# A change to a kernel

A Trainium2 kernel in raw Bass for eight cores. Each change is traced through the code before it is run; then its result is given, and at the end why.

## The inputs

From the reference program:

~~~python
kernel_name = 'mk_seq_postln_d2_jaxref_1024_09e852'
~~~

The reference program's inputs, by name, type and shape, before any split over the cores:

~~~text
L0_attn_x: float32 [8, 2048, 1024]
L0_attn_wq: float32 [1024, 256]
L0_attn_bq: float32 [256]
L0_attn_wqc: float32 [256, 896]
L0_attn_bqc: float32 [896]
L0_attn_wqr: float32 [1024, 128]
L0_attn_bqr: float32 [128]
L0_attn_wkv: float32 [1024, 256]
L0_attn_bkv: float32 [256]
L0_attn_wkr: float32 [1024, 128]
L0_attn_bkr: float32 [128]
L0_attn_wkc: float32 [256, 896]
L0_attn_bkc: float32 [896]
L0_attn_wv: float32 [256, 1024]
L0_attn_bv: float32 [1024]
L0_attn_wo: float32 [1024, 1024]
L0_attn_bo: float32 [1024]
L0_ffn_Wg: float32 [1024, 32]
L0_ffn_W1: float32 [32, 1024, 512]
L0_ffn_W2: float32 [32, 512, 1024]
L0_ffn_W3: float32 [32, 1024, 512]
L0_ffn_Ws1: float32 [1024, 1024]
L0_ffn_Ws2: float32 [1024, 1024]
L0_ffn_Ws3: float32 [1024, 1024]
L1_attn_wq: float32 [64, 1024]
L1_attn_wk: float32 [64, 1024]
L1_attn_wv: float32 [64, 1024]
L1_attn_wo: float32 [1024, 64]
L1_ffn_w_gate: int32 [3072, 1024]
L1_ffn_w_up: int32 [3072, 1024]
L1_ffn_w_down: int32 [1024, 3072]
~~~

## The kernel

This version passes the check below. Parts that the changes do not touch are left out, as marked.

~~~python
import math
import numpy as np
import ml_dtypes
import concourse.bass as bass
import concourse.mybir as mybir
from concourse.bass import IndirectOffsetOnAxis
from concourse.bass_utils import run_bass_kernel_spmd
F32 = mybir.dt.float32
BF16 = mybir.dt.bfloat16
I32 = mybir.dt.int32
U32 = mybir.dt.uint32
U8 = mybir.dt.uint8
AF = mybir.ActivationFunctionType
ALU = mybir.AluOpType
AX = mybir.AxisListType
S = 2048
D = 1024
NCH = 4
EXP = 32
CAP = 384
NBLK = EXP * 3
INVQ = 1.0 / 127.0
LNEPS = 1e-5
BIG = 1 << 20
RSQRT_MAGIC = float(0x5F3759DF)
UNITS = [(c, dd) for c in range(NCH) for dd in range(8)]
FIRST = [0]
for _c, _dd in UNITS:
    FIRST.append(FIRST[-1] + 4 * (_c + 1))
NSTEP = FIRST[-1]
STEP = []
# ... lines 32 to 34 left out
MASKED = [0]
for _u, _c, _dd, _kb in STEP:
    MASKED.append(MASKED[-1] + (_kb >= 4 * _c))
DIRECT = tuple(e for e in range(EXP) if e % 4 != 3)
STAGED = tuple(e for e in range(EXP) if e not in DIRECT)
CASTS = [("sh", 0), ("sh", 1)] + [("ex", e) for e in STAGED]
SWI = [(0, 0), (0, 1), (1, 0), (1, 1)] + [(2 + e, None) for e in range(EXP)] \
    + [(34, 2), (34, 3), (35, 2), (35, 3)] + [(36 + f, c) for f in range(6) for c in range(NCH)]
HSLOT = {u: i % 2 for i, u in enumerate(SWI)}
BANK = {"b0": 0, "b1": 1, "b2": 2, "b3": 3, "b4": 4, "b5": 5, "f6": 6, "f7": 7,
        "p0": 0, "p1": 2, "d4": 4, "d5": 5}
def source(p):
    if p < 2:
        return "sh", p
    if p < 34:
        e = p - 2
        return ("direct", e) if e in DIRECT else ("ex", e)
    if p < 36:
        return "sh", p - 34
    return "ffn", p - 36
def weights_ready(p):
    if source(p)[0] == "direct":
        n = 2 if p >= 5 else 6
        return [("wd", p, i) for i in range(n)]
    return [("wl", p)]
LOADED = {}
_sum = {}
for _p in range(42):
# ... lines 63 to 65 left out
    _sum[_q] = (_a + 64, _b + 32) if _kind == "direct" else (_a + 16, _b + 16)
    LOADED[_p] = ("w13_" + _q,) + _sum[_q] + ("w2_" + _q,)
def row_load(i):
    return ("yl", i // 2, i % 2)
def norm_one(tiles):
    a, b, c, d = tiles
    q = a // 4
    out = []
    for t in tiles:
        out += [("op", t, 0), ("oa", t, 0), ("op", t, 1), ("oa", t, 1)]
    out += [("L1", q), ("L2", a), ("L3", a)]
    for t in tiles:
        out += [("tp", t, 0), ("te", t, 0), ("tp", t, 1)]
        if t < d:
# ... lines 80 to 85 left out
def attention_plan():
    extra = {}
    def put(pos, item):
        extra.setdefault(int(pos), []).append(item)
# ... lines 90 to 107 left out
    for c in range(3):
        items = norm_one([4 * c + t for t in range(4)])
        begin = FIRST[8 * (c + 1)] + 10
        end = NSTEP + 9 if c == 2 else FIRST[8 * (c + 2)] - 4
        for i, it in enumerate(items):
            put(begin + (end - begin) * i / len(items), it)
            if it == ("op", 7, 1):
                put(begin + (end - begin) * i / len(items), ("ly", 3))
    return extra
def build_sequence():
    seq = []
    for c in range(NCH):
        seq += [("A", c, m) for m in range(3)]
        if c:
            seq.append(("G7", c - 1))
        seq += [("A", c, m) for m in range(3, 6)]
        if c + 2 < NCH:
            seq.append(("lx", c + 2))
        if c == 1:
            seq += [("lwo",), ("cast", 0)]
        if c >= 2:
            seq.append(("B", c - 2))
        if c:
            seq += [("SQ", c - 1, i) for i in range(3)]
        seq += [("V", c, j) for j in range(8)]
        for i in range(16):
            if c and i < 13:
                seq.append(("SQ", c - 1, i + 3))
            if i < 14:
                seq.append(("C", c, i))
            if c:
                seq.append(("N", c - 1, i))
            if c and i == 8:
                seq.append(("NX", c - 1, 0))
        if c:
            seq.append(("NX", c - 1, 1))
        seq.append(("RP", c))
        if c:
            seq.append(("NM", c - 1))
    seq += [("G7", 3), ("ly", 0), ("cast", 1), ("ly", 1), ("ly", 2)]
    extra = attention_plan()
    for g in range(NSTEP + 12):
        if g < NSTEP:
            seq.append(("S", g))
        if 2 <= g < NSTEP + 2:
            seq.append(("X", g - 2))
        if g == NSTEP + 1:
            seq += [("wl", 0), ("lt", 0), ("lt", 1), ("wl", 1)]
        seq += extra.get(g, [])
    late = norm_one([12, 13, 14, 15])
    first = [it for it in late if it[0] in ("op", "oa", "L1")]
    rest = [it for it in late if it[0] not in ("op", "oa", "L1")]
    seq += first + [("lt", 2)] + weights_ready(2)
    swi = []
    units = SWI[:4]
    for i, (p, c) in enumerate(units):
        for m in range(4):
            swi.append(("gu", p, c, m))
            if i:
                q, b = units[i - 1]
                swi += [("dn", q, b, 2 * m), ("dn", q, b, 2 * m + 1)]
                if m == 3 and b == 1:
                    swi += weights_ready(q + 3)
            take = 5
            swi += rest[:take]
            del rest[:take]
            if (i, m) == (2, 0):
                swi += rest
                rest = []
                swi.append(("lt", 3))
            if (i, m) == (2, 2):
                swi += [("tabs",)] + [("gt", b) for b in range(4)]
            if i == 3 and m >= 1:
                swi.append(("tr", m - 1))
    seq += swi
    for e in range(EXP):
        for m in range(4):
            seq.append(("eg", e, m))
            if (e, m) == (0, 0):
                seq += [("gt", b) for b in range(4, 11)]
            if e == 0:
                seq += [("dn", 1, 1, 2 * m), ("dn", 1, 1, 2 * m + 1)]
                if m == 3:
                    seq += weights_ready(4)
            elif m < 3:
                seq += [("ed", e - 1, 2 * m), ("ed", e - 1, 2 * m + 1), ("sc", 3 * (e - 1) + m)]
            if e + 1 < EXP and m < 3:
                b = 3 * (e + 1) + m
                seq.append(("tr", b))
                if b + 8 < NBLK:
                    seq.append(("gt", b + 8))
            if e and m == 2:
                seq += weights_ready(e + 4)
            if source(e + 3)[0] == "direct" and e >= 2 and m < 2:
                seq += [("wd", e + 3, 2 * m + 2), ("wd", e + 3, 2 * m + 3)]
    units = SWI[36:40]
    for i, (p, c) in enumerate(units):
        for m in range(4):
            seq.append(("gu", p, c, m))
            if i == 0:
                if m < 3:
                    seq += [("ed", 31, 2 * m), ("ed", 31, 2 * m + 1), ("sc", 93 + m)]
                    if m == 2:
                        seq.append(("wl", 36))
                else:
                    seq += [("wl1",), ("yl", 0, 0), ("yl", 0, 1), ("yl", 1, 0)]
            else:
                q, b = units[i - 1]
                seq += [("dn", q, b, 2 * m), ("dn", q, b, 2 * m + 1)]
                if m == 3 and b == 3 and q == 34:
                    seq.append(("wl", 37))
                for tt in {(1, 2): (0, 1), (1, 3): (2, 3)}.get((i, m), (m + 4,) if i == 2 else ()):
                    for hh in range(2):
                        seq += [("cb", tt, hh), row_load(2 * tt + hh + 3)]
                if q == 35:
                    seq += [row_load(16 + 2 * m + 3), row_load(16 + 2 * m + 4)]
                if i == 1 and m == 3 or i == 2 and m == 3:
                    seq.append(("MS", 2, i - 1, 0, 4))
                if i >= 2:
                    seq += [("M2", 4 * (i - 2) + m), ("t2", 4 * (i - 2) + m)]
                if i == 3:
                    seq.append(("kv", m))
    seq.append(("MS", 2, 2, 0, 4))
    for t in range(4):
        for hh in range(2):
            seq.append(("dn", 35, 3, 2 * t + hh))
            if 2 * (12 + t) + hh + 3 < 32:
                seq.append(row_load(2 * (12 + t) + hh + 3))
        seq += [("M2", 8 + t), ("t2", 8 + t), ("kv", 4 + t)]
    seq += [("wl", 38), ("MS", 2, 3, 0, 4), ("Q", 0), ("M2", 12), ("Q", 1), ("kv", 8), ("t2", 12),
            ("M2", 13), ("kv", 9), ("t2", 13), ("M2", 14), ("kv", 10), ("kv", 11), ("Q", 2), ("t2", 14),
            ("M2", 15), ("kv", 12), ("kv", 13), ("t2", 15), ("kv", 14), ("kv", 15), ("Q", 3), ("en",)]
    def third(c):
        return [("cx", c)] + [("ou", 4 * c + t, hf) for t in range(4) for hf in range(2)] \
            + [("MS", 3, c, 0, 4)]
    def back(c):
        return [it for t in range(4) for it in (("N2", 4 * c + t), ("t3", 4 * c + t))]
    seq += third(0) + back(0)
    units = SWI[40:]
    for i, (p, c) in enumerate(units):
        pieces = third(c + 1) + back(c + 1) if p == 36 and c < 3 else []
        for m in range(4):
            seq.append(("gu", p, c, m))
            seq += pieces[5 * m:5 * m + 5 if m < 3 else None]
            if i:
                q, b = units[i - 1]
                seq += [("dn", q, b, 2 * m), ("dn", q, b, 2 * m + 1)]
                if q == 41 and m == 3:
                    seq += [("MS", 4, b, 0, 4)] + [("Z", 4 * b + t) for t in range(4)]
                if m == 3 and b == 3 and q + 3 < 42:
                    seq.append(("wl", q + 3))
    for t in range(4):
        seq += [("dn", 41, 3, 2 * t), ("dn", 41, 3, 2 * t + 1)]
        if t == 1:
            seq += [("MS", 4, 3, 0, 2), ("Z", 12), ("Z", 13)]
        if t > 1:
            seq += [("MS", 4, 3, t, t + 1), ("Z", 12 + t)]
    return seq
SEQ = build_sequence()
class SelfSem:
    def __init__(self, eng, handle):
        self.eng = eng
        self.handle = handle
        self.n = 0
    def mark(self, instr):
        self.n += 1
        return instr.then_inc(self.handle, 1)
    def wait(self):
        self.eng.wait_ge(self.handle, self.n)
class Kern:
    def __init__(self):
        nc = bass.Bass("TRN2", target_bir_lowering=False)
        self.nc = nc
        self.sems = {}
        self.filled = {}
        self.taken = {}
        self.done = {}
        d = {}
        def din(name, shape, dt=F32):
            d[name] = nc.dram_tensor(name, shape, dt, kind="ExternalInput").ap()
        def dmid(name, shape, dt):
            return nc.dram_tensor(name, shape, dt, kind="Internal").ap()
# ... lines 290 to 311 left out
        self.out_d = nc.dram_tensor("y_out", [S, D], F32, kind="ExternalOutput").ap()
        def sb(name, shape, dt):
            return nc.alloc_sbuf_tensor(name, shape, dt).ap()
        self.psum = nc.alloc_psum_tensor("psum", [128, 4096], F32).ap()
# ... lines 316 to 345 left out
        self.scr = sb("scratch", [128, 206336], U8)
        self.memory()
    def at(self, off, elems, dt):
        size = 2 if dt == BF16 else 4
        return self.scr[:, off:off + elems * size].bitcast(dt)
    def memory(self):
# ... lines 352 to 358 left out
        self.xt = [h(23552 + 8192 * i, 4096).rearrange("p (k n) -> p k n", k=8) for i in range(2)]
        self.lat = {"kv": h(39936, 1024).rearrange("p (k n) -> p k n", k=2),
                    "q": h(41984, 1024).rearrange("p (k n) -> p k n", k=2)}
        self.bv_b = f(44032, 1024)
# ... lines 363 to 371 left out
        self.E = [h(180224 + 2048 * i, 1024).rearrange("p (i n) -> p i n", i=2) for i in range(3)]
        self.cx = [f(186368 + 2048 * i, 512) for i in range(2)]
        self.rb = [f(190464 + 2048 * i, 512) for i in range(2)]
        self.xb = [h(194560 + 2048 * i, 1024) for i in range(2)]
# ... lines 376 to 381 left out
        self.ones8 = f(205824, 128)[0:8, :]
        self.xT = h(81920, 16 * 1024).rearrange("p (t k n) -> p t k n", t=16, k=8)
        w13 = (114688, 139264, 65536)
        w2 = (131072, 155648, 163840)
        self.w13f = [h(o, 8192) for o in w13]
        self.w2f = [h(o, 4096) for o in w2]
        self.w13 = [w.rearrange("p (g k n) -> p g k n", g=2, k=8) for w in self.w13f]
        self.w2 = [w.rearrange("p (k n) -> p k n", k=4) for w in self.w2f]
        self.h = [h(172032 + 4096 * i, 2048).rearrange("p (k n) -> p k n", k=4) for i in range(2)]
# ... lines 391 to 399 left out
        self.l1wo = h(199680, 1024)[0:64, :]
        self.kv = h(201728, 2048).rearrange("p (t n) -> p t n", t=16)
        self.Q = h(180224, 2048)[0:64, :].rearrange("p (c n) -> p c n", c=4)
        self.l1c = h(184320, 2048)[0:64, :].rearrange("p (c n) -> p c n", c=4)
        self.en = h(188416, 64)[0:64, :]
    def __getitem__(self, name):
        if name not in self.sems:
            self.sems[name] = self.nc.alloc_semaphore(name=name)
        return self.sems[name]
    def bank(self, slot, n=1):
        b = BANK[slot]
        return self.psum[:, b * 512:(b + n) * 512]
    def take(self, slot, key):
        n = self.taken.get(slot, 0)
        self.taken[slot] = n + 1
        self.filled[key] = (slot, n + 1)
        return n, self["free_" + slot], self["full_" + slot]
    def stat(self, tt):
        o, r = 80 * (tt // 4 % 2), tt % 4
        s = self.st
        return s[:, o + 12 * r:o + 12 * r + 12], s[:, o + 68 + r:o + 69 + r], s[:, o + 72 + r:o + 73 + r]
    def use(self, key):
        slot, n = self.filled[key]
        return self["full_" + slot], n, self["free_" + slot], slot
def swi_last(p):
    if 2 <= p < 34:
        return ("ed", p - 2, 5)
    return ("dn", p, 1 if p < 2 else 3, 7)
def combined(i):
    tt, hf = i // 2, i % 2
    return ("cb", tt, hf) if tt < 8 else ("dn", 35, tt // 4, 2 * (tt % 4) + hf)
def fslot(i):
    return "f6" if i % 2 == 0 else "f7"
def norm_slot(tt, i):
    return "f7" if tt < 12 else fslot(i)
def context_bank(K, u, i):
    b = 4 + (2 * u + i) % 3
    return K.psum[:, b * 512:(b + 1) * 512]
# ... lines 438 to 443 left out
    slot = "b%d" % ((28 * c + m) % 6)
    n, free, full = K.take(slot, ("A", c, m))
# ... lines 446 to 448 left out
        mm = t.matmul(K.bank(slot), K.wA[:, m, k, :], x[:, k, :], start=(k == 0), stop=(k == 7))
    mm.then_inc(full, 1)
def pe_value(K, t, c, j):
    tt, hf = j // 2, j % 2
    if c == 0 and j == 0:
        t.wait_ge(K["wv"], 16)
    if j == 0:
        full, n, evacuated, slot = K.use(("A", c, 1))
        t.wait_ge(evacuated, n)
    slot = "b%d" % ((28 * c + 6 + j) % 6)
    n, free, full = K.take(slot, ("V", c, j))
# ... lines 460 to 462 left out
        mm = t.matmul(K.bank(slot), K.lat["kv"][:, k, tt * 128:(tt + 1) * 128],
                      K.wv[:, k, hf * 512:(hf + 1) * 512], start=(k == 0), stop=(k == 1))
    mm.then_inc(full, 1)
def pe_content(K, t, c, i):
# ... lines 467 to 471 left out
    if i == 7:
        full, n, evacuated, slot = K.use(("A", c, 3))
        t.wait_ge(evacuated, n)
    slot = "b%d" % ((28 * c + 14 + i) % 6)
    n, free, full = K.take(slot, ("C", c, i))
# ... lines 477 to 480 left out
        mm = t.matmul(K.bank(slot), K.wc[nm][:, k, m * 128:(m + 1) * 128], src[:, k, :],
                      start=(k == 0), stop=(k == 1))
    mm.then_inc(full, 1)
def pe_norms(K, t, c, i):
    slot = "f6" if i < 8 and c < 3 else "f7"
    if i % 8 == 0:
        n, free, full = K.take(slot, ("N", c, i // 8))
# ... lines 488 to 493 left out
    mm = t.matmul(K.bank(slot)[0:8, :], K.sel[:, dd * 8:(dd + 1) * 8], K.sq[i % 4],
                  start=(dd == 0), stop=(dd == 7))
    if dd == 7:
        mm.then_inc(K["full_" + slot], 1)
    else:
        mm.then_inc(K["sqmm"], 1)
def pe_bound(K, t, c):
    slot = "f6" if c < 2 else "f7"
    n, free, full = K.take(slot, ("B", c))
    t.wait_ge(free, n)
    t.wait_ge(K["diag"], c + 1)
    t.matmul(K.bank(slot)[:, 0:8], K.ones8, K.diag8, start=True, stop=True).then_inc(full, 1)
# ... lines 506 to 517 left out
        mm = t.matmul(ps[:, i, 128 * j:512],
                      K.k[po:po + 64, kb // 4, dd, (kb % 4) * 128:(kb % 4 + 1) * 128],
                      K.q[po:po + 64, c, dd, 128 * j:512], start=True, stop=True)
    mm.then_inc(K["score"], 1)
def pe_head(K, t, g, i):
    u, c, dd, kb = STEP[g]
    j = max(kb - 4 * c, 0)
    return t.matmul(context_bank(K, u, i)[:, 128 * j:512], K.v[:, kb, dd, 64 * i:64 * i + 128],
                    K.E[g % 3][:, i, 128 * j:512], start=(kb == 0), stop=(kb == 4 * c + 3))
# ... lines 527 to 552 left out
    slot = norm_slot(tt, hf)
    n, free, full = K.take(slot, ("op", tt, hf))
    t.wait_ge(free, n)
    for k in range(8):
        mm = t.matmul(K.bank(slot), K.q[:, c, k, r * 128:(r + 1) * 128],
                      K.wo[:, k, hf * 512:(hf + 1) * 512], start=(k == 0), stop=(k == 7))
    mm.then_inc(full, 1)
def pe_transpose32(K, t, tt, hf):
    slot = norm_slot(tt, hf)
    n, free, full = K.take(slot, ("tp", tt, hf))
    t.wait_ge(free, n)
    if hf == 0:
        t.wait_ge(K["yn1"], tt + 1)
    for j in range(4):
        k = 4 * hf + j
        mm = t.transpose(K.bank(slot)[:, j * 128:(j + 1) * 128], K.y[:, tt, k * 128:(k + 1) * 128],
                         K.identf)
    mm.then_inc(full, 1)
def pe_router(K, t, tt):
    slot = norm_slot(tt, tt)
    n, free, full = K.take(slot, ("rt", tt))
    t.wait_ge(free, n)
    for hf in range(2):
        f, m, evacuated, s = K.use(("tp", tt, hf))
        t.wait_ge(evacuated, m)
    for k in range(8):
        mm = t.matmul(K.bank(slot)[:, 0:32], K.xtf[:, k, :], K.wg[:, k * 32:(k + 1) * 32],
                      start=(k == 0), stop=(k == 7))
    mm.then_inc(full, 1)
def pe_prefix(K, t, c):
    slot = norm_slot(4 * c, 0)
    n, free, full = K.take(slot, ("pf", c))
    t.wait_ge(free, n)
    t.wait_ge(K["M"], c + 1)
    for r in range(4):
        o = K.bank(slot)[:, r * 32:(r + 1) * 32]
        mm = t.matmul(o, K.upper, K.M[:, r * 32:(r + 1) * 32], start=True, stop=False)
        for s in range(r):
            mm = t.matmul(o, K.allone, K.M[:, s * 32:(s + 1) * 32], start=False, stop=False)
        mm = t.matmul(o, K.allone, K.mrun, start=False, stop=True)
    mm.then_inc(full, 1)
def act_proj(K, a, c, m):
    full, n, free, slot = K.use(("A", c, m))
# ... lines 596 to 607 left out
def act_content(K, a, c, i):
    nm, m = ("k", i) if i < 7 else ("q", i - 7)
    full, n, free, slot = K.use(("C", c, i))
    a.wait_ge(full, n)
    dst = K.k[:, c, m, :] if nm == "k" else K.q[:, c, m, :]
    b = K.bkc if nm == "k" else K.bqc
    a.activation(dst, K.bank(slot), AF.Gelu, bias=b[:, m:m + 1]).then_inc(free, 1)
def act_rope_gelu(K, a, c):
    a.wait_ge(K["roped"], 2 * c + 2)
    a.activation(K.q[:, c, 7, :], K.rope["q"], AF.Gelu).then_inc(K["g7"], 1)
    a.activation(K.k[:, c, 7, :], K.rope["k"], AF.Gelu).then_inc(K["g7"], 1)
def act_exp(K, a, g):
    u, c, dd, kb = STEP[g]
    a.wait_ge(K["score"], g + 1)
    if dd == 0 and kb == 0:
        full, n, copied, slot = K.use(("B", c))
        a.wait_ge(copied, n)
    if g >= 3:
        a.wait_ge(K["ctx"], g - 2)
    j = max(kb - 4 * c, 0)
    ps = K.psum[:, (g % 2) * 1024:(g % 2 + 1) * 1024].rearrange("p (i n) -> p i n", i=2)
    a.activation(K.E[g % 3][:, :, 128 * j:512], ps[:, :, 128 * j:512], AF.Exp,
                 bias=K.negmb[:, c * 8 + dd:c * 8 + dd + 1], scale=0.125).then_inc(K["exp"], 1)
# ... lines 631 to 644 left out
def act_route(K, a, c):
    a.wait_ge(K["rsub"], c + 1)
    a.activation(K.sub, K.sub, AF.Exp)
    a.activation(K.t4, K.t4, AF.Exp).then_inc(K["rexp"], 1)
def rsqrt(K, v, own, x, half, r, a):
    bits = r.bitcast(I32)
    v.tensor_scalar(half, x, -0.5, None, ALU.mult)
# ... lines 652 to 662 left out
def dve_value(K, v, c, j):
    tt, hf = 4 * c + j // 2, j % 2
    full, n, free, slot = K.use(("V", c, j))
    if c == 0 and j == 0:
        v.wait_ge(K["bias"], 64)
    v.wait_ge(full, n)
    dst = K.v[:, tt, 4 * hf:4 * hf + 4, :].rearrange("p d (b n) -> p d b n", b=3)[:, :, 0:3:2, :]
    v.tensor_tensor(dst, K.bank(slot).rearrange("p (d i n) -> p d i n", d=4, i=2),
                    K.bv_b[:, hf * 512:(hf + 1) * 512].rearrange("p (d i n) -> p d i n", d=4, i=2),
                    ALU.add).then_inc(free, 1)
def dve_rope(K, v, own, c):
    for i, nm in enumerate("qk"):
        x, r = K.rope[nm], K.rot[nm]
        v.wait_ge(K["rot" + nm], 32 * (c + 1))
        if i == 0:
            v.wait_ge(K["cs%d" % (c % 2)], 32 * (c // 2 + 1))
        v.tensor_tensor(r, r, K.sin[c % 2], ALU.mult)
        own.mark(v.tensor_tensor(x, x, K.cos[c % 2], ALU.mult))
        own.wait()
        v.tensor_tensor(x, x, r, ALU.add).then_inc(K["roped"], 1)
# ... lines 683 to 685 left out
        full, n, free, slot = K.use(("C", c, dd + (7 if i < 8 else 0)))
# ... lines 687 to 691 left out
        full, n, free, slot = K.use(("N", freed // 16, freed % 16 // 8))
# ... lines 693 to 697 left out
def dve_norm_max(K, v, own, c, i):
    full, n, free, slot = K.use(("N", c, i))
    v.wait_ge(full, n)
    v.reduce_max(K.nrm8[:, 4 * i + c:4 * i + c + 1], K.bank(slot)[0:8, :], axis=AX.X).then_inc(free, 1)
    v.wait_ge(free, n)
def dve_bound(K, v, own, c):
# ... lines 704 to 716 left out
    own.wait()
    v.tensor_scalar(K.diag8, K.ident8, K.nr[:, 5:6], None, ALU.mult).then_inc(K["diag"], 1)
def dve_negmb(K, v, c):
    full, n, free, slot = K.use(("B", c))
    v.wait_ge(full, n)
    v.tensor_copy(K.negmb[:, c * 8:(c + 1) * 8], K.bank(slot)[:, 0:8]).then_inc(free, 1)
def dve_mask(K, v, g):
    u, c, dd, kb = STEP[g]
    j = kb - 4 * c
    e = K.E[g % 3][:, :, 128 * j:128 * j + 128]
    v.wait_ge(K["exp"], g + 1)
    v.tensor_tensor(e, e, K.tri.rearrange("p (i n) -> p i n", i=2), ALU.mult).then_inc(K["msk"], 1)
def dve_evac(K, v, u, i):
    cx, p = K.cx[u % 2], 64 * i
    if i:
        v.wait_ge(K["ctx"], FIRST[u + 1])
        if u >= 2:
            v.wait_ge(K["nrm"], u - 1)
    else:
        v.wait_ge(K["lns"], 2 * u + 1)
    v.tensor_copy(cx[p:p + 64, :], context_bank(K, u, i)[p:p + 64, :]).then_inc(K["cxe"], 1)
def dve_norm(K, v, u):
    c, dd = UNITS[u]
    v.wait_ge(K["rcp"], u + 1)
    v.wait_ge(K["cxe"], 2 * u + 2)
    v.tensor_tensor(K.q[:, c, dd, :], K.cx[u % 2], K.rb[u % 2], ALU.mult).then_inc(K["nrm"], 1)
def dve_half_stats(K, v, tt, hf):
    s = K.stat(tt)[0]
    v.bn_stats(s[:, 6 * hf:6 * hf + 6], K.y[:, tt, hf * 512:(hf + 1) * 512]).then_inc(K["st"], 1)
    K.done["st"] = K.done.get("st", 0) + 1
    K.done["st", tt] = K.done["st"]
def dve_outproj(K, v, tt, hf):
    full, n, free, slot = K.use(("op", tt, hf))
    if hf == 0:
        v.wait_ge(K["yx%d" % (tt // 4)], 16)
    v.wait_ge(full, n)
    y = K.y[:, tt, hf * 512:(hf + 1) * 512]
    v.tensor_tensor(y, y, K.bank(slot), ALU.add).then_inc(free, 1)
    v.wait_ge(free, n)
    dve_half_stats(K, v, tt, hf)
def dve_stats(K, v, own, norm, c, lo, hi):
    o = 80 * (c % 2)
    col = lambda f, k=1: K.st[:, o + f + lo * k:o + f + hi * k]
    v.wait_ge(K["st"], K.done["st", 4 * c + hi - 1])
    mv = K.st[:, o + 48:o + 56].rearrange("p (t k) -> p t k", k=2)
    for t in range(lo, hi):
        op = v.bn_aggr(mv[:, t, :], K.st[:, o + 12 * t:o + 12 * t + 12])
    own.mark(op)
    own.wait()
    mean = mv[:, lo:hi, 0:1].rearrange("p t o -> p (t o)")
    own.mark(v.tensor_scalar(col(56), mv[:, lo:hi, 1:2].rearrange("p t o -> p (t o)"), LNEPS, None, ALU.add))
    own.wait()
    rsqrt(K, v, own, col(56), col(60), col(68), col(64))
    v.scalar_tensor_tensor(col(72), mean, -1.0, col(68), ALU.mult, ALU.mult).then_inc(K["rstd%d" % norm], 1)
    K.done["rstd%d" % norm] = K.done.get("rstd%d" % norm, 0) + 1
    for t in range(lo, hi):
        K.done["rstd%d" % norm, 4 * c + t] = K.done["rstd%d" % norm]
def dve_norm1_row(K, v, tt):
    _, rstd, shift = K.stat(tt)
    v.wait_ge(K["rstd1"], K.done["rstd1", tt])
    if tt >= 2:
        v.wait_ge(K["xn%d" % (tt % 2)], 16 * (tt // 2))
    v.tensor_scalar(K.xb[tt % 2], K.y[:, tt, :], rstd, shift, ALU.mult, ALU.add).then_inc(K["xb1"], 1)
def dve_norm1_y(K, v, tt):
    _, rstd, shift = K.stat(tt)
    v.wait_ge(K["xb1"], tt + 1)
    y = K.y[:, tt, :]
    v.tensor_scalar(y, y, rstd, shift, ALU.mult, ALU.add).then_inc(K["yn1"], 1)
def dve_transpose32(K, v, tt, hf):
    full, n, free, slot = K.use(("tp", tt, hf))
    v.wait_ge(full, n)
    if tt and hf == 0:
        v.wait_ge(K["xtb"], tt)
        if tt % 4 == 0:
            v.wait_ge(K["slot"], tt // 4)
    v.tensor_copy(K.xtf[:, 4 * hf:4 * hf + 4, :],
                  K.bank(slot).rearrange("p (k n) -> p k n", k=4)).then_inc(free, 1)
def dve_row_t(K, v, tt):
    for hf in range(2):
        full, n, free, slot = K.use(("tp", tt, hf))
        v.wait_ge(free, n)
    if tt:
        v.wait_ge(K["x1s"], 16 * tt)
    v.tensor_copy(K.xtb, K.xtf).then_inc(K["xtb"], 1)
def dve_logits(K, v, tt):
    full, n, free, slot = K.use(("rt", tt))
    v.wait_ge(full, n)
    v.tensor_copy(K.lgc[:, (tt % 4) * 32:(tt % 4) * 32 + 32], K.bank(slot)[:, 0:32]).then_inc(free, 1)
def dve_choose(K, v, own, c):
    for r in range(4):
        full, n, free, slot = K.use(("rt", 4 * c + r))
# ... lines 808 to 836 left out
def dve_slots(K, v, own, c):
    full, n, free, slot = K.use(("pf", c))
# ... lines 839 to 846 left out
    if c < 3:
        own.mark(v.reduce_sum(K.mtot.rearrange("p (e o) -> p e o", o=1),
                              K.M.rearrange("p (t e) -> p e t", t=4), axis=AX.X))
    own.wait()
    if c < 3:
        own.mark(v.tensor_tensor(K.mrun, K.mrun, K.mtot, ALU.add))
    own.mark(v.tensor_scalar(K.jj, K.pos, 128.0, None, ALU.is_ge))
    own.mark(v.tensor_scalar(K.rk, K.pos, float(CAP), float(BIG), ALU.is_ge, ALU.mult))
    own.wait()
    own.mark(v.scalar_tensor_tensor(K.jj, K.pos, 256.0, K.jj, ALU.is_ge, ALU.add))
    own.mark(v.scalar_tensor_tensor(K.rk, K.pos, float(NBLK), K.rk, ALU.mult, ALU.add))
    own.wait()
    own.mark(v.scalar_tensor_tensor(K.rk, K.ixf, 3.0, K.rk, ALU.mult, ALU.add))
    own.wait()
    own.mark(v.scalar_tensor_tensor(K.rk, K.jj, float(1 - 128 * NBLK), K.rk, ALU.mult, ALU.add))
    own.wait()
    v.wait_ge(K["rexp"], c + 1)
    own.mark(v.reduce_sum(K.se.rearrange("p (t o) -> p t o", o=1),
                          K.sub.rearrange("p (t e) -> p t e", t=4), axis=AX.X))
    v.tensor_copy(K.sidx[:, c * 16:(c + 1) * 16], K.rk)
    own.wait()
    own.mark(v.reciprocal(K.se, K.se))
    own.wait()
    pw = K.payload.bitcast(F32).rearrange("p (t r w) -> p t r w", t=16, r=4)
    v.tensor_tensor(pw[:, 4 * c:4 * c + 4, :, 2:3].rearrange("p t r o -> p t (r o)"),
                    K.t4.rearrange("p (t r) -> p t r", t=4),
                    K.se.rearrange("p (t o) -> p t o", o=1).broadcast_to([128, 4, 4]),
                    ALU.mult).then_inc(K["slot"], 1)
def pe_gate_up(K, t, p, c, m):
    s = p % 3
    if m == 0:
        t.wait_ge(K[LOADED[p][0]], LOADED[p][1])
        if (p, c) in ((0, 0), (0, 1), (34, 2), (34, 3)):
            t.wait_ge(K["x1l%d" % c], 16)
        if p == 36:
            for tt in (4 * c + 2, 4 * c + 3):
                full, n, evacuated, slot = K.use(("t3", tt))
                t.wait_ge(evacuated, n)
    slot = "p%d" % (m % 2)
    n, free, full = K.take(slot, ("gu", p, c, m))
    if n:
        t.wait_ge(free, n)
    for g in range(2):
        o = K.bank(slot, 2)[:, g * 512:(g + 1) * 512].rearrange("p (t n) -> p t n", t=4)
        for k in range(8):
            mm = t.matmul(o, K.w13[s][:, g, k, m * 128:(m + 1) * 128], K.xT[:, 4 * c:4 * c + 4, k, :],
                          start=(k == 0), stop=(k == 7))
    mm.then_inc(full, 1)
def pe_down(K, t, p, c, j):
    s, hb = p % 3, K.h[HSLOT[p, c]]
    r, hf = j // 2, j % 2
    if j == 0:
        t.wait_ge(K[LOADED[p][3]], LOADED[p][2])
        full, n, multiplied, slot = K.use(("gu", p, c, 2))
        t.wait_ge(multiplied, n)
        full, n, multiplied, slot = K.use(("gu", p, c, 3))
        t.wait_ge(multiplied, n)
    slot = "d%d" % (4 + hf)
    n, free, full = K.take(slot, ("dn", p, c, j))
    if n:
        t.wait_ge(free, n)
    for k in range(4):
        mm = t.matmul(K.bank(slot), hb[:, k, r * 128:(r + 1) * 128],
                      K.w2[s][:, k, hf * 512:(hf + 1) * 512], start=(k == 0), stop=(k == 3 and p != 35))
    if p == 35:
        i = 8 * c + j
        t.wait_ge(K["yr%d" % (i % 3)], 16 * (i // 3 + 1))
        for k in range(4):
            mm = t.matmul(K.bank(slot), K.identb, K.yr[i % 3][:, k, :], start=False, stop=(k == 3))
    mm.then_inc(full, 1)
def pe_expert_gate_up(K, t, e, m):
    p = e + 2
    s = p % 3
    if m == 0:
        t.wait_ge(K[LOADED[p][0]], LOADED[p][1])
        for b in (3 * e + 1, 3 * e + 2):
            full, n, evacuated, slot = K.use(("tr", b))
            t.wait_ge(evacuated, n)
    slot = "p%d" % (m % 2)
    n, free, full = K.take(slot, ("eg", e, m))
    t.wait_ge(free, n)
    for g in range(2):
        o = K.bank(slot, 2)[:, g * 512:g * 512 + CAP]
        for k in range(8):
            mm = t.matmul(o, K.w13[s][:, g, k, m * 128:(m + 1) * 128], K.xe[e % 2][:, k, :],
                          start=(k == 0), stop=(k == 7))
    mm.then_inc(full, 1)
def pe_expert_down(K, t, e, j):
    s, hb = (e + 2) % 3, K.h[HSLOT[e + 2, None]]
    r, hf = j // 2, j % 2
    if j == 0:
        t.wait_ge(K[LOADED[e + 2][3]], LOADED[e + 2][2])
        full, n, multiplied, slot = K.use(("eg", e, 2))
        t.wait_ge(multiplied, n)
        full, n, multiplied, slot = K.use(("eg", e, 3))
        t.wait_ge(multiplied, n)
    slot = "d%d" % (4 + hf)
    n, free, full = K.take(slot, ("ed", e, j))
    t.wait_ge(free, n)
    for k in range(4):
        mm = t.matmul(K.bank(slot), hb[:, k, r * 128:(r + 1) * 128],
                      K.w2[s][:, k, hf * 512:(hf + 1) * 512], start=(k == 0), stop=(k == 3))
    mm.then_inc(full, 1)
def pe_rows(K, t, b):
    slot = fslot(b)
    n, free, full = K.take(slot, ("tr", b))
    t.wait_ge(free, n)
    t.wait_ge(K["xg%d" % (b % 8)], 16 * (b // 8 + 1))
    for k in range(8):
        mm = t.transpose(K.bank(slot).bitcast(BF16)[:, k * 128:(k + 1) * 128],
                         K.xg[b % 8][:, k * 128:(k + 1) * 128], K.identb)
    mm.then_inc(full, 1)
def pe_combine(K, t, tt, hf):
    slot, i = fslot(hf), 2 * tt + hf
    n, free, full = K.take(slot, ("cb", tt, hf))
    t.wait_ge(free, n)
    t.wait_ge(K["yr%d" % (i % 3)], 16 * (i // 3 + 1))
    for r in range(4):
        mm = t.matmul(K.bank(slot), K.identb, K.yr[i % 3][:, r, :], start=(r == 0), stop=(r == 3))
    mm.then_inc(full, 1)
def pe_rows_back(K, t, tt, norm):
    slot = fslot(tt)
    n, free, full = K.take(slot, ("t%d" % norm, tt))
    t.wait_ge(free, n)
    t.wait_ge(K["row%d" % norm], tt + 1)
    for k in range(8):
        mm = t.transpose(K.bank(slot).bitcast(BF16)[:, k * 128:(k + 1) * 128],
                         K.xb2[tt % 2][:, k * 128:(k + 1) * 128], K.identb)
    mm.then_inc(full, 1)
def pe_keyval(K, t, tt):
    slot = fslot(tt)
    n, free, full = K.take(slot, ("kv", tt))
    t.wait_ge(free, n)
    f, m, evacuated, s = K.use(("t2", tt))
    t.wait_ge(evacuated, m)
    if tt == 0:
        t.wait_ge(K["l1w"], 48)
    for k in range(8):
        mm = t.matmul(K.bank(slot)[:, 0:128], K.xT[:, tt, k, :], K.l1wkv[:, k, :],
                      start=(k == 0), stop=(k == 7))
    mm.then_inc(full, 1)
def pe_query(K, t, c):
    slot = "d%d" % (4 + c % 2)
    n, free, full = K.take(slot, ("Q", c))
    t.wait_ge(free, n)
    for tt in (4 * c + 2, 4 * c + 3):
        f, m, evacuated, s = K.use(("t2", tt))
        t.wait_ge(evacuated, m)
    o = K.bank(slot)[0:64, :].rearrange("p (t n) -> p t n", t=4)
    for k in range(8):
        mm = t.matmul(o, K.l1wq[:, k, :], K.xT[:, 4 * c:4 * c + 4, k, :], start=(k == 0), stop=(k == 7))
    mm.then_inc(full, 1)
def pe_energy(K, t):
    n, free, full = K.take("p0", ("en",))
    t.wait_ge(free, n)
    for tt in (14, 15):
        f, m, evacuated, s = K.use(("kv", tt))
        t.wait_ge(evacuated, m)
    for tt in range(16):
        mm = t.matmul(K.bank("p0")[0:64, 0:64], K.kv[:, tt, 0:64], K.kv[:, tt, 64:128],
                      start=(tt == 0), stop=(tt == 15))
    mm.then_inc(full, 1)
def pe_linear_context(K, t, c):
    slot = fslot(c)
    n, free, full = K.take(slot, ("cx", c))
    t.wait_ge(free, n)
    f, m, evacuated, s = K.use(("Q", c))
    t.wait_ge(evacuated, m)
    f, m, evacuated, s = K.use(("en",))
    t.wait_ge(evacuated, m)
    t.matmul(K.bank(slot)[0:64, :], K.en, K.Q[:, c, :], start=True, stop=True).then_inc(full, 1)
def pe_linear_out(K, t, tt, hf):
    slot = "d%d" % (4 + hf)
    n, free, full = K.take(slot, ("ou", tt, hf))
    t.wait_ge(free, n)
    f, m, evacuated, s = K.use(("cx", tt // 4))
    t.wait_ge(evacuated, m)
    t.matmul(K.bank(slot), K.l1c[:, tt // 4, (tt % 4) * 128:(tt % 4 + 1) * 128],
             K.l1wo[:, hf * 512:(hf + 1) * 512], start=True, stop=True).then_inc(full, 1)
def act_gate(K, a, p, c, m):
    full, n, free, slot = K.use(("gu", p, c, m))
    a.wait_ge(full, n)
    a.activation(K.h[HSLOT[p, c]][:, m, :], K.bank(slot), AF.Silu,
                 scale=INVQ if p >= 36 else 1.0).then_inc(K["silu"], 1)
def act_expert_gate(K, a, e, m):
    full, n, free, slot = K.use(("eg", e, m))
    a.wait_ge(full, n)
    a.activation(K.h[HSLOT[e + 2, None]][:, m, 0:CAP], K.bank(slot)[:, 0:CAP],
                 AF.Silu).then_inc(K["silu"], 1)
def act_rows(K, a, b):
    full, n, free, slot = K.use(("tr", b))
    a.wait_ge(full, n)
    a.copy(K.xe[(b // 3) % 2][:, :, (b % 3) * 128:(b % 3 + 1) * 128],
           K.bank(slot).bitcast(BF16).rearrange("p (k n) -> p k n", k=8)).then_inc(free, 1)
# ... lines 1041 to 1044 left out
    full, n, free, slot = K.use(("ed", e, j))
# ... lines 1046 to 1053 left out
def act_norm_y(K, a, tt, norm):
    _, rstd, shift = K.stat(tt)
    a.wait_ge(K["row%d" % norm], tt + 1)
    y = K.y[:, tt, :]
    a.activation(y, y, AF.Identity, bias=shift, scale=rstd).then_inc(K["yn%d" % norm], 1)
def act_rows_back(K, a, tt, norm):
    full, n, free, slot = K.use(("t%d" % norm, tt))
    a.wait_ge(full, n)
    a.copy(K.xT[:, tt, :, :],
           K.bank(slot).bitcast(BF16).rearrange("p (k n) -> p k n", k=8)).then_inc(free, 1)
def act_keyval(K, a, tt):
    full, n, free, slot = K.use(("kv", tt))
    a.wait_ge(full, n)
    a.copy(K.kv[:, tt, :], K.bank(slot)[:, 0:128]).then_inc(free, 1)
def act_query(K, a, c):
    full, n, free, slot = K.use(("Q", c))
    a.wait_ge(full, n)
    a.activation(K.Q[:, c, :], K.bank(slot)[0:64, :], AF.Copy,
                 scale=math.sqrt(3.0) / 8.0).then_inc(free, 1)
def act_linear_context(K, a, c):
    full, n, free, slot = K.use(("cx", c))
    a.wait_ge(full, n)
    a.copy(K.l1c[:, c, :], K.bank(slot)[0:64, :]).then_inc(free, 1)
def act_final(K, a, tt):
    _, rstd, shift = K.stat(tt)
    a.wait_ge(K["rstd4"], K.done["rstd4", tt])
    y = K.y[:, tt, 512:1024]
    a.activation(y, y, AF.Identity, bias=shift, scale=rstd).then_inc(K["outa"], 1)
def silu_count(u, m):
    return 4 * SWI.index(u) + m + 1
def dve_up(K, v, p, c, m):
    full, n, free, slot = K.use(("gu", p, c, m))
    v.wait_ge(K["silu"], silu_count((p, c), m))
    hb = K.h[HSLOT[p, c]][:, m, :]
    v.tensor_tensor(hb, hb, K.bank(slot, 2)[:, 512:1024], ALU.mult).then_inc(free, 1)
def dve_down(K, v, p, c, j):
    full, n, free, slot = K.use(("dn", p, c, j))
    tt, hf = 4 * c + j // 2, j % 2
# ... lines 1092 to 1117 left out
def dve_expert_up(K, v, e, m):
    full, n, free, slot = K.use(("eg", e, m))
    v.wait_ge(K["silu"], silu_count((e + 2, None), m))
    hb = K.h[HSLOT[e + 2, None]][:, m, 0:CAP]
    v.tensor_tensor(hb, hb, K.bank(slot, 2)[:, 512:512 + CAP], ALU.mult).then_inc(free, 1)
def dve_expert_down(K, v, e, j):
# ... lines 1124 to 1126 left out
    full, n, free, slot = K.use(("ed", e, j))
# ... lines 1128 to 1135 left out
def dve_combine(K, v, tt, hf):
    full, n, free, slot = K.use(("cb", tt, hf))
    c = tt // 4
    y = K.y[:, tt, hf * 512:(hf + 1) * 512]
    f, m, added, s = K.use(("dn", 1, c, 2 * (tt % 4) + hf))
    v.wait_ge(added, m)
    v.wait_ge(full, n)
    v.tensor_tensor(y, y, K.bank(slot), ALU.add).then_inc(free, 1)
    v.wait_ge(free, n)
    dve_half_stats(K, v, tt, hf)
def dve_norm_row(K, v, tt, norm):
    _, rstd, shift = K.stat(tt)
    v.wait_ge(K["rstd%d" % norm], K.done["rstd%d" % norm, tt])
    prior = ("t%d" % norm, tt - 2) if tt >= 2 else ("t%d" % (norm - 1), tt + 14)
    if prior in K.filled:
        full, n, free, slot = K.use(prior)
        v.wait_ge(full, n)
    v.tensor_scalar(K.xb2[tt % 2], K.y[:, tt, :], rstd, shift, ALU.mult,
                    ALU.add).then_inc(K["row%d" % norm], 1)
def dve_energy(K, v):
    full, n, free, slot = K.use(("en",))
    v.wait_ge(full, n)
    v.tensor_copy(K.en, K.bank(slot)[0:64, 0:64]).then_inc(free, 1)
def dve_linear_out(K, v, tt, hf):
    full, n, free, slot = K.use(("ou", tt, hf))
# ... lines 1161 to 1171 left out
def dve_final(K, v, tt):
    _, rstd, shift = K.stat(tt)
    v.wait_ge(K["rstd4"], K.done["rstd4", tt])
    y = K.y[:, tt, 0:512]
    v.tensor_scalar(y, y, rstd, shift, ALU.mult, ALU.add).then_inc(K["outv"], 1)
def tensor_program(K, t):
    for it in SEQ:
# ... lines 1179 to 1226 left out
    for it in SEQ:
# ... lines 1228 to 1263 left out
    for it in SEQ:
# ... lines 1265 to 1324 left out
def pool_input(K, g, c):
    x = K.d["xt"][c].rearrange("p (k n) -> p k n", k=8)
    for i in range(2):
        g.dma_start(K.xt[c % 2][:, 4 * i:4 * i + 4, :],
                    x[:, 4 * i:4 * i + 4, :]).then_inc(K["xt%d" % (c % 2)], 16)
def pool_cast(K, g, k):
    if k >= 2:
        g.wait_ge(K["cast%d" % (k % 2)], 16 * (k // 2))
    kind, i = CASTS[k]
    src = K.d["wsh" if kind == "sh" else "wex"][i]
    g.dma_start(K.stage[kind][i], src, max_dma_last_dim=4096).then_inc(K["cast%d" % (k % 2)], 16)
def pool_residual(K, g, c):
    g.wait_ge(K["ly%d" % c], 16)
    g.dma_start(K.y[:, 4 * c:4 * c + 4, :],
                K.d["xr"].rearrange("(t p) d -> p t d", p=128)[:, 4 * c:4 * c + 4, :],
                accum_op=ALU.add).then_inc(K["yx%d" % c], 16)
def pool_slots(K, g, c):
    g.wait_ge(K["slot"], c + 1)
    if c == 0:
        g.wait_ge(K["sl0"], 16)
    for i in range(16 * c, 16 * c + 16):
        g.indirect_dma_start(K.slots, IndirectOffsetOnAxis(K.sidx[:, i:i + 1], 0),
                             K.payload[:, 4 * i:4 * i + 4], None, bounds_check=K.edge["slots"],
                             oob_is_err=False).then_inc(K["sl"], 16)
def pool_gather(K, g, b):
# ... lines 1350 to 1364 left out
        full, n, free, slot = K.use(("tr", b - 8))
        g.wait_ge(full, n)
    g.indirect_dma_start(K.xg[b % 8], None, K.xn1, IndirectOffsetOnAxis(K.tabs[:, 4 * b:4 * b + 1], 0),
                         bounds_check=K.edge["rows"], oob_is_err=False).then_inc(K["xg%d" % (b % 8)], 16)
def pool_scatter(K, g, b):
    for hf in range(2):
        full, n, evacuated, slot = K.use(("ed", b // 3, 2 * (b % 3) + hf))
        g.wait_ge(evacuated, n)
    g.indirect_dma_start(K.pairs, IndirectOffsetOnAxis(K.tabs[:, 4 * b + 1:4 * b + 2], 0),
                         K.og[b % 6], None, bounds_check=K.edge["pairs"],
                         oob_is_err=False).then_inc(K["sct%d" % (b % 6)], 16)
def pool_weights(K, g, p, i):
    s, (kind, w) = p % 3, source(p)
    if i == 0 and p == 2:
        for hf in range(2):
# ... lines 1380 to 1382 left out
        full, n, free, slot = K.use(swi_last(p - 3))
        g.wait_ge(full, n)
    src = K.d["wex"][w][:, 2048 * i:2048 * (i + 1)]
    if i < 4:
        g.dma_start(K.w13f[s][:, 2048 * i:2048 * (i + 1)], src).then_inc(K[LOADED[p][0]], 16)
    else:
        g.dma_start(K.w2f[s][:, 2048 * (i - 4):2048 * (i - 3)], src).then_inc(K[LOADED[p][3]], 16)
def pool_ffn_weights(K, g, p):
    s, (kind, w) = p % 3, source(p)
    full, n, free, slot = K.use(swi_last(p - 3))
    g.wait_ge(full, n)
    g.dma_start(K.w13f[s], K.d["wff"][w][:, 0:8192]).then_inc(K[LOADED[p][0]], 16)
    g.dma_start(K.w2f[s], K.d["wff"][w][:, 8192:12288]).then_inc(K[LOADED[p][3]], 16)
def pool_linear_weights(K, g):
    for i in range(6):
        g.wait_ge(K["sct%d" % i], 16 * 16)
    g.dma_start(K.l1wq, K.d["l1wq"].rearrange("p (k n) -> p k n", k=8)).then_inc(K["l1w"], 16)
    g.dma_start(K.l1wkv, K.d["l1wkv"].rearrange("p (k n) -> p k n", k=8)).then_inc(K["l1w"], 16)
    g.dma_start(K.l1wo, K.d["l1wo"]).then_inc(K["l1w"], 16)
def gpsimd_program(K, g):
    K.edge = {"slots": g.to_reg(128 * NBLK - 1), "rows": g.to_reg(S - 1), "pairs": g.to_reg(4 * S - 1)}
# ... lines 1404 to 1413 left out
    for it in SEQ:
# ... lines 1415 to 1437 left out
def sync_rope_tables(K, s, c):
    s.dma_start(K.cos[c % 2], K.d["ropecos"][:, c * 512:(c + 1) * 512]).then_inc(K["cs%d" % (c % 2)], 16)
    s.dma_start(K.sin[c % 2], K.d["ropesin"][:, c * 512:(c + 1) * 512]).then_inc(K["cs%d" % (c % 2)], 16)
def sync_rotate(K, s, c, m):
    nm = "q" if m == 4 else "k"
    full, n, evacuated, slot = K.use(("A", c, m))
    s.wait_ge(evacuated, n)
    s.dma_start(K.rot[nm][0:64, :], K.rope[nm][64:128, :]).then_inc(K["rot" + nm], 16)
    s.dma_start(K.rot[nm][64:128, :], K.rope[nm][0:64, :]).then_inc(K["rot" + nm], 16)
def sync_rows_in(K, s, c):
    if c == 0:
        full, n, free, slot = K.use(("C", 3, 13))
        s.wait_ge(full, n)
        for j in (6, 7):
            full, n, evacuated, slot = K.use(("V", 3, j))
            s.wait_ge(evacuated, n)
    if c == 3:
        for hf in range(2):
# ... lines 1456 to 1460 left out
def sync_weights(K, s, p):
# ... lines 1462 to 1465 left out
        for hf in range(2):
# ... lines 1467 to 1469 left out
        full, n, free, slot = K.use(swi_last(p - 3))
# ... lines 1471 to 1473 left out
    st = K.stage[kind][w]
    s.dma_start(K.w13f[p % 3], st[:, 0:8192]).then_inc(K[LOADED[p][0]], 16)
    s.dma_start(K.w2f[p % 3], st[:, 8192:12288]).then_inc(K[LOADED[p][3]], 16)
def sync_program(K, s):
    d = K.d
# ... lines 1479 to 1497 left out
    for it in SEQ:
# ... lines 1499 to 1543 left out
def build_program():
    K = Kern()
    with K.nc.Block() as blk:
        @blk.tensor
        def _(t):
            tensor_program(K, t)
        @blk.vector
        def _(v):
            vector_program(K, v)
        @blk.scalar
        def _(a):
            scalar_program(K, a)
        @blk.gpsimd
        def _(g):
            gpsimd_program(K, g)
        @blk.sync
        def _(s):
            sync_program(K, s)
    return K
def tiles(w, k):
    return np.ascontiguousarray(w.reshape(k, 128, -1).transpose(1, 0, 2).reshape(128, -1))
def prep_shared(inputs):
# ... lines 1566 to 1598 left out
    out["iota32"] = np.tile(np.arange(32, dtype=f)[None, :], (128, 1))
# ... lines 1600 to 1623 left out
def kernel(**inputs):
    x = np.asarray(inputs["L0_attn_x"], np.float32)
    shared = prep_shared(inputs)
    K = build_program()
# ... lines 1628 to 1637 left out
~~~

## The check

Each version is built for the chip and then run in the instruction-level simulator with its race detector on. The run must end, and the outputs must be finite and agree with the reference within bounds. A version can fail by a data race, a semaphore race, a deadlock, NaN or inf, wrong values, a read of memory that it has not written, or a refusal by the build. The simulator fills memory that was never written with NaN and refuses most reads of bytes that still belong to an earlier tile.

## Change 1, to the kernel above

~~~diff
--- before.py
+++ after.py
@@ -139,9 +139,10 @@
                 seq.append(("N", c - 1, i))
             if c and i == 8:
                 seq.append(("NX", c - 1, 0))
+            if i == 11:
+                seq.append(("RP", c))
         if c:
             seq.append(("NX", c - 1, 1))
-        seq.append(("RP", c))
         if c:
             seq.append(("NM", c - 1))
     seq += [("G7", 3), ("ly", 0), ("cast", 1), ("ly", 1), ("ly", 2)]
@@ -203,7 +204,11 @@
     units = SWI[36:40]
     for i, (p, c) in enumerate(units):
         for m in range(4):
+            if i >= 2:
+                seq.append(("M2", 4 * (i - 2) + m))
             seq.append(("gu", p, c, m))
+            if i >= 2:
+                seq.append(("t2", 4 * (i - 2) + m))
             if i == 0:
                 if m < 3:
                     seq += [("ed", 31, 2 * m), ("ed", 31, 2 * m + 1), ("sc", 93 + m)]
@@ -223,32 +228,40 @@
                     seq += [row_load(16 + 2 * m + 3), row_load(16 + 2 * m + 4)]
                 if i == 1 and m == 3 or i == 2 and m == 3:
                     seq.append(("MS", 2, i - 1, 0, 4))
-                if i >= 2:
-                    seq += [("M2", 4 * (i - 2) + m), ("t2", 4 * (i - 2) + m)]
                 if i == 3:
                     seq.append(("kv", m))
     seq.append(("MS", 2, 2, 0, 4))
     for t in range(4):
+        seq.append(("M2", 8 + t))
+        if t == 2:
+            seq.append(("MS", 2, 3, 0, 2))
         for hh in range(2):
             seq.append(("dn", 35, 3, 2 * t + hh))
             if 2 * (12 + t) + hh + 3 < 32:
                 seq.append(row_load(2 * (12 + t) + hh + 3))
-        seq += [("M2", 8 + t), ("t2", 8 + t), ("kv", 4 + t)]
-    seq += [("wl", 38), ("MS", 2, 3, 0, 4), ("Q", 0), ("M2", 12), ("Q", 1), ("kv", 8), ("t2", 12),
-            ("M2", 13), ("kv", 9), ("t2", 13), ("M2", 14), ("kv", 10), ("kv", 11), ("Q", 2), ("t2", 14),
-            ("M2", 15), ("kv", 12), ("kv", 13), ("t2", 15), ("kv", 14), ("kv", 15), ("Q", 3), ("en",)]
+        seq += [("t2", 8 + t), ("kv", 4 + t)]
+        if t == 3:
+            seq.append(("M2", 12))
+    seq += [("wl", 38), ("MS", 2, 3, 2, 4), ("M2", 13), ("t2", 12), ("Q", 0), ("t2", 13), ("M2", 14),
+            ("kv", 8), ("kv", 9), ("M2", 15), ("Q", 1), ("t2", 14), ("kv", 10), ("t2", 15), ("kv", 11),
+            ("Q", 2), ("kv", 12), ("kv", 13), ("kv", 14), ("kv", 15), ("Q", 3), ("en",)]
+    def out(c, tiles):
+        return [("ou", 4 * c + t, hf) for t in tiles for hf in range(2)]
+    def back(c, tiles):
+        return [("N2", 4 * c + t) for t in tiles], [("t3", 4 * c + t) for t in tiles]
+    first, second = back(0, (0, 1)), back(0, (2, 3))
+    seq += [("cx", 0)] + out(0, (0, 1)) + [("MS", 3, 0, 0, 2)] + first[0] + out(0, (2, 3)) + first[1] \
+        + [("gh", 36, 0, 0), ("gh", 36, 0, 1), ("MS", 3, 0, 2, 4)] + second[0] + second[1]
     def third(c):
-        return [("cx", c)] + [("ou", 4 * c + t, hf) for t in range(4) for hf in range(2)] \
-            + [("MS", 3, c, 0, 4)]
-    def back(c):
-        return [it for t in range(4) for it in (("N2", 4 * c + t), ("t3", 4 * c + t))]
-    seq += third(0) + back(0)
+        rows = [it for t in range(4) for it in (("N2", 4 * c + t), ("t3", 4 * c + t))]
+        return [[("cx", c)] + out(c, (0, 1)), out(c, (2, 3)) + [("MS", 3, c, 0, 4)] + rows[:1],
+                rows[1:4] + rows[4:5], rows[5:]]
     units = SWI[40:]
     for i, (p, c) in enumerate(units):
-        pieces = third(c + 1) + back(c + 1) if p == 36 and c < 3 else []
+        pieces = third(c + 1) if p == 36 and c < 3 else [[]] * 4
         for m in range(4):
             seq.append(("gu", p, c, m))
-            seq += pieces[5 * m:5 * m + 5 if m < 3 else None]
+            seq += pieces[m]
             if i:
                 q, b = units[i - 1]
                 seq += [("dn", q, b, 2 * m), ("dn", q, b, 2 * m + 1)]
@@ -874,6 +887,7 @@
                     ALU.mult).then_inc(K["slot"], 1)
 def pe_gate_up(K, t, p, c, m):
     s = p % 3
+    half = ("gu", p, c, m) in K.filled
     if m == 0:
         t.wait_ge(K[LOADED[p][0]], LOADED[p][1])
         if (p, c) in ((0, 0), (0, 1), (34, 2), (34, 3)):
@@ -883,15 +897,33 @@
                 full, n, evacuated, slot = K.use(("t3", tt))
                 t.wait_ge(evacuated, n)
     slot = "p%d" % (m % 2)
-    n, free, full = K.take(slot, ("gu", p, c, m))
-    if n:
-        t.wait_ge(free, n)
+    if half:
+        full = K["full_" + slot]
+    else:
+        n, free, full = K.take(slot, ("gu", p, c, m))
+        if n:
+            t.wait_ge(free, n)
+    lo = 2 if half else 0
     for g in range(2):
         o = K.bank(slot, 2)[:, g * 512:(g + 1) * 512].rearrange("p (t n) -> p t n", t=4)
         for k in range(8):
-            mm = t.matmul(o, K.w13[s][:, g, k, m * 128:(m + 1) * 128], K.xT[:, 4 * c:4 * c + 4, k, :],
-                          start=(k == 0), stop=(k == 7))
+            mm = t.matmul(o[:, lo:4, :], K.w13[s][:, g, k, m * 128:(m + 1) * 128],
+                          K.xT[:, 4 * c + lo:4 * c + 4, k, :], start=(k == 0), stop=(k == 7))
     mm.then_inc(full, 1)
+def pe_gate_up_half(K, t, p, c, m):
+    s = p % 3
+    t.wait_ge(K[LOADED[p][0]], LOADED[p][1])
+    for tt in (4 * c, 4 * c + 1):
+        full, n, evacuated, slot = K.use(("t3", tt))
+        t.wait_ge(evacuated, n)
+    slot = "p%d" % (m % 2)
+    n, free, full = K.take(slot, ("gu", p, c, m))
+    t.wait_ge(free, n)
+    for g in range(2):
+        o = K.bank(slot, 2)[:, g * 512:(g + 1) * 512].rearrange("p (t n) -> p t n", t=4)
+        for k in range(8):
+            t.matmul(o[:, 0:2, :], K.w13[s][:, g, k, m * 128:(m + 1) * 128],
+                     K.xT[:, 4 * c:4 * c + 2, k, :], start=(k == 0), stop=(k == 7))
 def pe_down(K, t, p, c, j):
     s, hb = p % 3, K.h[HSLOT[p, c]]
     r, hf = j // 2, j % 2
@@ -974,7 +1006,7 @@
                          K.xb2[tt % 2][:, k * 128:(k + 1) * 128], K.identb)
     mm.then_inc(full, 1)
 def pe_keyval(K, t, tt):
-    slot = fslot(tt)
+    slot = fslot(tt + 1)
     n, free, full = K.take(slot, ("kv", tt))
     t.wait_ge(free, n)
     f, m, evacuated, s = K.use(("t2", tt))
~~~

### Trace

1. The hunks, in order.
   - `("RP", c)` moves from the end of a chunk to i = 11. It touches `rope`, `rot`, `cos`/`sin` and `roped`.
   - `M2`/`t2` for tiles 0 to 7 move to either side of `gu`. They touch `xb2`, f6/f7, `row2`, `yn2` and `xT`.
   - The tail of layer 0 is reordered. `MS 2,3` splits into rows 0-2 and 2-4 of the statistics at `o = 80`, and `kv`, `Q`, `M2` and `t2` are reshuffled.
   - Chunk 0 of layer 1 is split in two, with `gh` items; `third` returns four lists.
   - `pe_gate_up` gains `half`, and `pe_gate_up_half` is new. Both touch p0/p1.
   - `pe_keyval` moves to `fslot(tt + 1)`.

2. RP. Can DVE block at i = 11 on something that needs a later DVE item? `dve_rope` waits `rotq`/`rotk >= 32*(c+1)` and `cs`. The rotations come from `sync_rotate`, which waits for the evacuation of A(c,4) and A(c,5). Those items stand before the V loop and their evacuator is ACT (`act_proj`, partly left out). None of them needs SQ 15 or N 12, which come after RP. For c = 0 there are no SQ items and RP follows C(0,11). The reader, `act_rope_gelu`, waits `roped >= 2*c + 2` from `G7`, one chunk later. ACT overwrites `rope` for chunk c+1 only after that `G7` in SEQ. The dispatch of RP on the sync queue is left out. In the printed code the earlier place only advances the producer.

3. M2 at units 2 and 3. At i = 2, m = 0, `M2 0` needs `K.done["rstd2", 0]`, set while `MS 2,0` is emitted at i = 1, m = 3, which is earlier. At i = 3, `M2 4` needs `MS 2,1`, emitted at i = 2, m = 3: earlier again. `dve_norm_row(tt)` waits the full count of `t2 tt-2`. M2 2 needs t2 0 and M2 7 needs t2 5, and both stand earlier. For tiles 0 and 1 the key `("t1", ...)` is not in `filled`, so there is no wait.

   What if `xb2` shares bytes with an earlier buffer? Its offset is left out. M2 0 follows the combines of tiles 0 to 3, whose PE reads wait `yr`; the loads behind `yr` are left out, so nothing more is claimed.

4. Does ACT's in-place `y` write race? `act_norm_y` waits `row2 >= tt + 1`, which DVE raises on completing its read. The `dn` work of that stretch touches chunks 2 and 3 while these tiles are 0 to 7. `t2` writes `xT` tiles 0 to 7 while `gu` at units 2 and 3 reads tiles 8 to 15. The slots also hold: t2 now precedes cb on f6/f7, but PE takes in SEQ order and each take waits `free >= n`, so two evacuating engines on one semaphore remain serialised.

5. The split `MS 2,3,0,2`. At t = 2 the items dn(35,3,0..3) are already emitted, so `K.done["st", 13]` exists (the `dve_down` body is partly left out; the unsplit form needed the same record at 15). The columns are st 80+56..., rows 0 and 1, and rstd/shift at 148, 149, 152, 153. Those are also tiles 4 and 5 of chunk 1, which ACT reads as `bias=shift, scale=rstd`. Is DVE's earlier write ordered behind ACT's reads? M2 4 to 7 now precede gu(35,3,0) to gu(35,3,3). `dve_up(35,3,3)` waits `silu_count` of an ACT instruction issued after norm_y 7, and the Trainium skill's PSUM page calls the ScalarE queue strict FIFO. `act_rows_back` and the row chain lie behind it too. The wait `v.wait_ge(K["silu"], silu_count((p, c), m))` closes this.

   Then `MS 2,3,2,4` uses rows 2 and 3: disjoint columns of width 2, the form already used with `lo, hi` by `MS 4,3`.

6. The tail order. M2 8 to 11 wait t2 6 to 9, all earlier. M2 12 waits t2 10 and its rstd comes from the first half. M2 13 stands after the second MS and waits t2 11. Then t2 12, Q0, t2 13, M2 14 (waits t2 12), kv 8, kv 9, M2 15 (waits t2 13), Q1, t2 14, kv 10, t2 15, kv 11, Q2, kv 12 to 15, Q3, en. Each t2 waits a row already emitted. Every kv has its t2 earlier, and Q3 follows t2 15. All tiles appear once: t2 8-11 in the loop and 12-15 here; kv 4-7 in the loop and 8-15 here.

7. `kv` on the opposite slot: kv 4 takes f7 while t2 8 takes f6. `act_keyval` reads the slot through `K.use`, so no evacuator hardcodes it. The output is 128 columns in one bank, and ACT evacuates both kinds in SEQ order.

8. Layer 1 chunk 0. cx 0, ou tiles 0 and 1, `MS 3,0,0,2`, N2 0 and 1 (prior t2 14, 15: earlier), ou tiles 2 and 3, t3 0 and 1, `MS 3,0,2,4`, N2 2 and 3 (prior t3 0, 1), t3 2 and 3. `MS 3,0` reuses o = 0 of tiles 8 to 11. DVE has by then consumed ou, which waits cx evacuated by ACT behind norm_y 11. The second MS writes columns 70, 71, 74, 75, not those ACT reads for tiles 0 and 1. For `third(1)` the lists hold cx, ou 4-5; ou 6-7, MS, N2 4; t3 4, N2 5, t3 5, N2 6; t3 6, N2 7, t3 7. All are present, and each N2 follows the t3 two before it.

9. `gh`. Who calls `pe_gate_up_half`? No hunk adds a call, and `tensor_program` has no hunk; its body is left out. Each engine walks one SEQ containing other engines' kinds, so a kind that the walk does not know is presumably passed over. In that case `("gu", 36, 0, 0) in K.filled` is False at emission. `half` is False, `lo` is 0, `o[:, 0:4, :]` is the whole range, and the t3 2, 3 waits cover tiles 0 and 1 too, as ACT evacuates in order.

10. If it were dispatched, would the accumulation survive? The half runs groups with columns 0-255 of both banks of p0 and p1, complete before the second half starts. The second `start=True` clears bits over the bank, not data, by the Trainium skill's PSUM page, and nothing accumulates onto columns 0-255 again. One take and one `full` increment per pair follow, and matmuls complete in order. The p0 take waits for `en` to be freed. Either reading gives the same values.

11. Weighing: no cycle, no unordered write and no missing producer appears in the printed lines. The riskiest new access is the early write of rstd rows at o = 80 by `MS 2,3,0,2`, closed by the silu wait in `dve_up`. The remaining doubt is the unseen dispatch of `gh` and unseen aliases of `xb2`. The forecast is a pass.

Verdict before the run: it passes the check (chance of passing: 81 in 100).

### Result

The version passed the check. It also gave the right result on a Trainium2 chip.

## Why change 1 passed

A near version failed with a data race:

~~~text
RaceCondition: Single-core race (core 0)
READ(scratch) without proper synchronization with prior op WRITE(scratch) which is DVE instruction #1214, but this READ is only synchronized with DVE instructions through #1213.
Prior Instruction I-14920 : DVE TensorScalarPtr out=[dt.bfloat16@scratch_set+97280:[[103168, 128], [1, 1024]]] in=[dt.float32@scratch_set+11264:[[51584, 128], [1, 1024]], dt.float32@st_set+71:[[160, 128], [1, 1]], dt.float32@st_set+75:[[160, 128], [1, 1]]] op0=AluOpType.mult reverse0=False op1=AluOpType.add reverse1=False apply_transpose=False is_tensor_scalar_addr=False is_scalar_tensor_tensor=False is_tensor_tensor_scan=False negate_second_output=False  update:S[row2]++1
[cut]
~~~

From that version to this one:

~~~diff
--- before.py
+++ after.py
@@ -241,5 +241,5 @@
                 seq.append(row_load(2 * (12 + t) + hh + 3))
         seq += [("t2", 8 + t), ("kv", 4 + t)]
-        if t == 2:
+        if t == 3:
             seq.append(("M2", 12))
     seq += [("wl", 38), ("MS", 2, 3, 2, 4), ("M2", 13), ("t2", 12), ("Q", 0), ("t2", 13), ("M2", 14),
~~~

The place most easily broken is the counter `row2`. `pe_rows_back` and `act_norm_y` wait for `tt + 1`, a count and not a tile, so `M2` must be issued in ascending tile order. Here `M2` 8 to 11 stand in the loop. `if t == 3:` then puts `M2` 12 after 11, and 13, 14 and 15 follow. Count 12 therefore means that tile 11's row is written.

The near version had `if t == 2:`, giving the order 10, 12, 11. `M2` 12 then raised `row2` to 12 and `M2` 11 raised it to 13, so `t2` 11's wait for 12 was met before tile 11's row was written.

The message fits. The prior write updates `row2` and takes its scalars from `st_set+71` and `+75`. These are 68 + 3 and 72 + 3, row 3 of the even statistics half. Its input offset 11264 is 11 × 1024, tile 11 if `y` starts at zero (its address is left out). The reader is synchronized one DVE instruction too early. The message is cut before naming it; it is likely the PE transpose of `t2` 11, which reads `xb2[1]`. The rule comes from the code and the message.

The trace in hindsight. The forecast was right, but the deciding property was never tested. Step 6 lists `M2` 8 to 15 in ascending order, yet for the `M2` rows it checks only each row's `t2` two before it, its statistics, and that each `t2`'s row is already emitted; the near version meets all three. Step 4 relies on `row2 >= tt + 1` for tiles 0 to 7 without asking whether the n-th increment belongs to tile n - 1, and no later step asks it for tile 11. Step 11 ranks the statistics columns first, while the near version broke on `row2`.

The recounted columns 148, 149, 152, 153 and 70, 71, 74, 75 hold.

Step 9 rests on a guess about `tensor_program`; steps 2, 3, 5 and 8 lean partly on left-out lines. The pass settles the `xb2` alias doubt for this run, but not whether `gh` is dispatched.

To carry over. When items that raise one shared counter are reordered, and their readers wait for an index plus one, list the increments in issue order and check that the n-th one belongs to the item its waiter means.
